# A change to a kernel

A Trainium2 kernel in raw Bass. Each change is traced through the code before it is run; then its result is given, and at the end why.

## The inputs

From the reference program:

~~~python
kernel_name = 'mk_conv_preact_d1_conv_nchw512_r2_c320a2'
_drawn_inputs = setup_inputs
def setup_inputs(seed: int=0):
    np.random.seed(seed)
    _w = jnp.asarray
    def _rec_inputs():
        import jax
        import jax.numpy as jnp
        _gk = jax.random.key(seed)
        x = -9.26e-05 + 0.9999 * jax.random.normal(jax.random.fold_in(_gk, 1), (32, 256, 48, 48), jnp.float32)
        return x
    x = _rec_inputs()
    def _L0_conv_setup():
        import jax, jax.numpy as jnp
        import numpy as np
        K = 3
        M = 4
        key = jax.random.key(seed)
        ks = jax.random.split(key, 10)
        N, C, H, W = (32, 256, 48, 48)
        Cm = C // M
        P = 256
        sc = 0.05
        x = jax.random.normal(ks[0], (N, C, H, W), jnp.float32)
        Wc = jax.random.normal(ks[1], (Cm, C), jnp.float32) * sc
        bc = jax.random.normal(ks[2], (Cm,), jnp.float32) * sc
        Wkk = jax.random.normal(ks[3], (K * K,), jnp.float32) * sc
        bkk = jax.random.normal(ks[4], (K * K,), jnp.float32) * sc
        Wck = jax.random.normal(ks[5], (Cm, 2), jnp.float32) * sc
        bck = jax.random.normal(ks[6], (Cm,), jnp.float32) * sc
        b_ad = jax.random.normal(ks[7], (Cm,), jnp.float32) * sc
        Wf = jax.random.normal(ks[8], (P, Cm), jnp.float32) * sc
        bf = jax.random.normal(ks[9], (P,), jnp.float32) * sc
        return {'x': x, 'Wc': Wc, 'bc': bc, 'Wkk': Wkk, 'bkk': bkk, 'Wck': Wck, 'bck': bck, 'b_ad': b_ad, 'Wf': Wf, 'bf': bf}
    _L0_conv_all = _L0_conv_setup()
    _L0_conv_in = {k: v for k, v in _L0_conv_all.items() if k in ('Wc', 'bc', 'Wkk', 'bkk', 'Wck', 'bck', 'b_ad', 'Wf', 'bf')}
    del _L0_conv_all
    return {'x': x, 'L0_conv_Wc': _L0_conv_in['Wc'], 'L0_conv_bc': _L0_conv_in['bc'], 'L0_conv_Wkk': _L0_conv_in['Wkk'], 'L0_conv_bkk': _L0_conv_in['bkk'], 'L0_conv_Wck': _L0_conv_in['Wck'], 'L0_conv_bck': _L0_conv_in['bck'], 'L0_conv_b_ad': _L0_conv_in['b_ad'], 'L0_conv_Wf': _L0_conv_in['Wf'], 'L0_conv_bf': _L0_conv_in['bf']}
def setup_inputs(seed=0):
    import zlib
    import numpy as np
    out = dict(_drawn_inputs(seed))
    spreads = {}
    factors = {'L0_conv_bc': 4.168,
     'L0_conv_Wkk': 64.0,
     'L0_conv_bkk': 8.0,
     'L0_conv_b_ad': 8.0,
     'L0_conv_bf': 4.329}
    for name, (base, spread) in spreads.items():
        noise = np.random.default_rng([zlib.crc32(name.encode()), seed]).standard_normal(out[name].shape)
        drawn = base * np.exp(spread * noise) if base else spread * noise
        out[name] = jnp.asarray(drawn.astype(out[name].dtype))
    for name, factor in factors.items():
        out[name] = (out[name] * factor).astype(out[name].dtype)
    return out
~~~

## The kernel

This version passes the check below. Parts that the changes do not touch are left out, as marked.

~~~python
from contextlib import ExitStack
import numpy as np
import concourse.bass as bass
import concourse.mybir as mybir
from concourse.alu_op_type import AluOpType as ALU
ACT = mybir.ActivationFunctionType
F32 = mybir.dt.float32
F16 = mybir.dt.float16
BF16 = mybir.dt.bfloat16
I32 = mybir.dt.int32
AX = mybir.AxisListType
P = 128
HALVES = 2
SIDE = 48
PIX = SIDE * SIDE
C = P * HALVES
CM = 64
K = 3
TAPS = K * K
TERMS = 3
BLOCK = SIDE // K
GROUP = 8
EPS = 1e-5
HROWS = SIDE // 2
HPIX = HROWS * SIDE
CHUNKS = 3
CROWS = HROWS // CHUNKS
CPIX = CROWS * SIDE
MAIN_ROWS = 10
MAIN = MAIN_ROWS * SIDE
REST_ROWS = HROWS - 2 * MAIN_ROWS
REST = REST_ROWS * SIDE
STACK_ROWS = 2 * (REST_ROWS + 1)
LEFT = 2
PITCH = LEFT + SIDE + 2
RING = 7
AHEAD = 5
MEAN, NEG = TAPS, TAPS + 1
FEATS = TAPS + 2
SQ = FEATS
STATS = FEATS + 1
ROOM = 16
HPAD = HPIX + ROOM
XN_BOUND = 136.0
F16_SAFE = 30000.0
EXPONENT_BITS = 0x7F800000
BANK = 512
CONV_BANKS = (0, 1)
F_BANK = 2
STATS_BANK = 7
KK_AT = 16
SHARED_AT = 32
SHARED = 4
OUT_UNITS = ((0, 0, 5), (0, 1, 2), (0, 2, 5), (1, 0, 2), (1, 2, 5), (1, 1, SHARED))
AIDED = (0, 3)
DIRECT = (1, 2, 4, 5)
LAST_UNITS = ((0, 2, 2), (1, 2, 5), (0, 0, 2), (0, 1, 5), (1, 0, 0), (1, 1, SHARED))
LAST_AIDED = 2
EARLY = 2
UNAIDED = 1
PIECES = ((0, MAIN, 0), (MAIN, MAIN, HPAD + REST), (2 * MAIN, REST, 2 * MAIN))
def count(images, add, per=1):
    return images * per + add
def wait(eng, sem, images, add=0, per=1):
    if count(images, add, per) > 0:
        eng.wait_ge(sem, count(images, add, per))
CONST_COLS = {
# ... lines 68 to 79 left out
def build(nc, x, consts, out):
    N = x.shape[0]
    assert N > RING
    ctx = ExitStack()
    with ctx:
        def sb(name, shape, dt=F32):
            return ctx.enter_context(nc.sbuf_tensor(name, shape, dt))
        def sem(name):
            return ctx.enter_context(nc.semaphore(name))
        const = sb("const", [P, sum(CONST_COLS.values())])
        first = dict(zip(CONST_COLS, np.cumsum([0, *CONST_COLS.values()]).tolist()))
        def part(name):
            return const[:, first[name]:first[name] + CONST_COLS[name]]
# ... lines 93 to 95 left out
        wft = part("wf_t").rearrange("p (t o) -> p t o", t=HALVES)
# ... lines 97 to 103 left out
        X = sb("X", [P, RING * HALVES * 2 * HPAD + 2 * BLOCK * SIDE])
# ... lines 105 to 114 left out
        dyn_a = sb("dyn_a", [P, TAPS, CM])
        dyn_b = sb("dyn_b", [P, TAPS, CM])
        dyn_hi = sb("dyn_hi", [P, 2, TAPS, CM], F16)
        dyn_lo = sb("dyn_lo", [P, 2, TAPS, CM], F16)
# ... lines 119 to 122 left out
        Y = sb("Y", [P, 2, HPIX])
        ps = ctx.enter_context(nc.psum_tensor("ps", [P, 8, BANK], F32))
# ... lines 125 to 136 left out
        neg_ready = sem("neg_ready")
        squares = sem("squares")
        var_ready = sem("var_ready")
        feats_read = sem("feats_read")
        std_ready = sem("std_ready")
        norm_step = sem("norm_step")
        wcn_ready = sem("wcn_ready")
        relu_ready = sem("relu_ready")
        gains_ready = sem("gains_ready")
        dyn_step = sem("dyn_step")
        dyn_hi_ready = sem("dyn_hi_ready")
        dyn_lo_ready = sem("dyn_lo_ready")
        f_mm = sem("f_mm")
        f_evac = sem("f_evac")
# ... lines 151 to 156 left out
        y_rest = sem("y_rest")
# ... lines 158 to 160 left out
        added = sem("added")
        xd = x.rearrange("n (p t) f -> n p t f", t=HALVES)
        od = out.rearrange("n (p t) f -> n p t f", t=HALVES)
        DYN_STEPS, NORM_STEPS, UNITS = 4, 3, len(OUT_UNITS)
        def inside(i):
            return 0 <= i < N
        def half(u, t):
            return (u * HALVES + t) * 2 * HPAD
        def pixels(u, t):
            at = half(u, t)
            return X[:, at:at + 2 * HPAD].rearrange("p (s f) -> p s f", s=2)[:, :, 0:HPIX]
        def wait_loaded(eng, u, lap, t):
            eng.wait_ge(loaded[u][t], (lap + 1) * 16)
        def squares_known(n):
            return 2 * n + 2 if n <= EARLY else n + EARLY + 3
        def means_known(n):
            return 2 * n + 1 if n <= EARLY + 1 else squares_known(n - 1)
        def aided(n, k):
            return n >= UNAIDED and k in AIDED
        def results(n, k):
            if n < UNAIDED:
                return UNITS * n + k + 1
            before = UNITS * UNAIDED + len(DIRECT) * (n - UNAIDED)
            return before + (DIRECT.index(k) + 1 if n < N - 1 else k + 1 - (k > LAST_AIDED))
        def evacuations(n, k):
            return len(AIDED) * (n - UNAIDED) + (AIDED.index(k) + 1 if n < N - 1 else 1)
        def wait_left(eng, n, k):
            if aided(n, k):
                eng.wait_ge(evacuated, evacuations(n, k))
            else:
                eng.wait_ge(result, results(n, k))
        def wait_last_left(eng, k):
            if k == LAST_AIDED:
                eng.wait_ge(evacuated, evacuations(N - 1, k))
            else:
                eng.wait_ge(result, results(N - 1, k))
        def unit_out(u, t, piece):
            _, width, at = PIECES[piece]
            at += half(u, t)
            pitch = width if piece < 2 else width + ROOM
            return X[:, at:at + 2 * pitch].rearrange("p (b f) -> p b f", b=2)[:, :, 0:width]
        def unit_banks(bank):
            if bank == SHARED:
                return (SHARED, STATS_BANK), SHARED_AT
            return (bank, bank + 1), 0
        def unit_psum(piece, bank):
            (a, b), at = unit_banks(bank)
            return ps[:, a:b + 1:b - a, at:at + PIECES[piece][1]]
        def rest_bank(n):
            return 5 if n == 0 else 4 if n == N - 1 else 3
        def unit_lone(t):
            return lone[:, t, :].rearrange("p (b f) -> p b f", b=2)
        block = ctx.enter_context(nc.Block())
        @block.sync
        def _(sp):
            def load(n, t):
                u, lap = n % RING, n // RING
                wait(sp, stored[u][t], lap, per=16)
                sp.dma_start(pixels(u, t), xd[n, :, t, :].rearrange("p (s f) -> p s f", s=2)) \
                    .then_inc(loaded[u][t], 16)
            def store(n, t):
                sp.wait_ge(result, results(n, 2 if t == 0 else 5))
                if aided(n, 3 * t):
                    sp.wait_ge(added, evacuations(n, 3 * t))
                sp.dma_start(od[n, :, t, :].rearrange("p (s f) -> p s f", s=2), pixels(n % RING, t)) \
                    .then_inc(stored[n % RING][t], 16)
            def store_last(k):
                t, piece, _ = LAST_UNITS[k]
                _, width, _ = PIECES[piece]
                at = (0, PIX - 2 * MAIN, 2 * MAIN)[piece]
                if k == LAST_AIDED:
                    sp.wait_ge(added, evacuations(N - 1, k))
                else:
                    wait_last_left(sp, k)
                sp.dma_start(od[N - 1, :, t, at:at + 2 * width].rearrange("p (b f) -> p b f", b=2),
                             unit_out((N - 1) % RING, t, piece)).then_inc(stored[(N - 1) % RING][t], 16)
            def stack_rows(f, part, n):
                u, lap = n % RING, n // RING
                if inside(n):
                    if part == 0:
                        sp.wait_ge(f_evac, count(n, 1, 2))
                    else:
                        sp.wait_ge(flo_ready, count(n, 1))
                    lanes = slice(CM * part, CM * (part + 1))
                    some = REST_ROWS + 1
                    sp.dma_start(stack[lanes, n % 2, 0:some, :], f[0:CM, n % 2, HROWS + 1 - some:HROWS + 1, :]) \
                        .then_inc(stacked[u], 16)
                    sp.dma_start(stack[lanes, n % 2, some:STACK_ROWS, :], f[CM:P, n % 2, 1:1 + some, :]) \
                        .then_inc(stacked[u], 16)
            load(0, 0)
            load(0, 1)
            sp.dma_start(const[:], consts).then_inc(const_in, 16)
            for n in range(1, AHEAD):
                load(n, 0)
                load(n, 1)
            stack_rows(f_hi, 0, 0)
            stack_rows(f_lo, 1, 0)
            for i in range(N):
                stack_rows(f_hi, 0, i + 1)
                if i + AHEAD < N:
                    load(i + AHEAD, 0)
                    load(i + AHEAD, 1)
                stack_rows(f_lo, 1, i + 1)
                if i > 0:
                    store(i - 1, 0)
                    store(i - 1, 1)
            for k in (0, 1, 3, 2, 4, 5):
                store_last(k)
            for b in range(RING):
                for t in range(HALVES):
                    pieces = len(LAST_UNITS) // HALVES if b == (N - 1) % RING else 1
                    sp.wait_ge(stored[b][t], 16 * (len(range(b, N, RING)) + pieces - 1))
        @block.gpsimd
        def _(pool):
            nc.gpsimd.memset(spare[:], 0.0).then_inc(pads_zero, 1)
            nc.gpsimd.memset(feats[:], 0.0).then_inc(pads_zero, 1)
            nc.gpsimd.memset(f_hi[:], 0.0).then_inc(pads_zero, 1)
            nc.gpsimd.memset(f_lo[:], 0.0).then_inc(pads_zero, 1)
            pool.wait_ge(weights_ready, 1)
            def add_to_x(n, k, t, piece, bank):
                out = unit_out(n % RING, t, piece)
                pool.wait_ge(evacuated, evacuations(n, k))
                nc.gpsimd.tensor_tensor(out, out, unit_lone(t), ALU.add).then_inc(added, 1)
            def add_x(k, n):
                if inside(n) and n < N - 1 and aided(n, k):
                    add_to_x(n, k, *OUT_UNITS[k])
            def add_x_last():
                add_to_x(N - 1, LAST_AIDED, *LAST_UNITS[LAST_AIDED])
            def weight_sums(n):
                u, lap = n % RING, n // RING
                if not inside(n):
                    return
                pool.wait_ge(gains_ready, count(n, 1))
                wait(pool, dyn_lo_ready, n)
                w0 = ck[:, 0:1, :].to_broadcast([P, TAPS, CM])
                w1 = ck[:, 1:2, :].to_broadcast([P, TAPS, CM])
                b0 = ck[:, 2:3, :].to_broadcast([P, TAPS, CM])
                g = pool_g[:, n % 2, :].unsqueeze(2).to_broadcast([P, TAPS, CM])
                s = mean_act[:, n % 2, 0:TAPS].unsqueeze(2).to_broadcast([P, TAPS, CM])
                nc.gpsimd.tensor_tensor(dyn_a[:], w0, g, ALU.mult).then_inc(dyn_step, 1)
                nc.gpsimd.tensor_tensor(dyn_b[:], w1, s, ALU.mult).then_inc(dyn_step, 1)
                pool.wait_ge(dyn_step, count(n, 2, DYN_STEPS))
                nc.gpsimd.tensor_tensor(dyn_a[:], dyn_a[:], dyn_b[:], ALU.add).then_inc(dyn_step, 1)
                pool.wait_ge(dyn_step, count(n, 3, DYN_STEPS))
                nc.gpsimd.tensor_tensor(dyn_a[:], dyn_a[:], b0, ALU.add).then_inc(dyn_step, 1)
            def f_low(n):
                u, lap = n % RING, n // RING
                if inside(n):
                    pool.wait_ge(f_evac, count(n, 2, 2))
                    inner = (slice(None), n % 2, slice(1, 1 + HROWS), slice(LEFT, LEFT + SIDE))
                    nc.gpsimd.tensor_tensor(f_lo[inner], f32[:], f_hi[inner], ALU.subtract) \
                        .then_inc(flo_ready, 1)
            weight_sums(0)
            f_low(0)
            weight_sums(1)
            f_low(1)
            for i in range(1, N):
                add_x(0, i - 1)
                weight_sums(i + 1)
                f_low(i + 1)
                add_x(3, i - 1)
            add_x_last()
        @block.scalar
        def _(act):
            act.wait_ge(pads_zero, 1)
            nc.scalar.activation(spare[:, 1:2], spare[:, 0:1], ACT.Sqrt)
            def leave(n, k, t, piece, bank):
                wait(act, added, evacuations(n, k) - 2)
                act.wait_ge(out_mm, count(n, k + 1, UNITS))
                nc.scalar.activation(unit_lone(t), unit_psum(piece, bank), ACT.Identity,
                                     bias=out_bias[:, t:t + 1]).then_inc(evacuated, 1)
            def unit(k, n):
                if inside(n) and n < N - 1 and aided(n, k):
                    leave(n, k, *OUT_UNITS[k])
            def unit_last():
                leave(N - 1, LAST_AIDED, *LAST_UNITS[LAST_AIDED])
            def y_main_last():
                act.wait_ge(main_mm, N)
                nc.scalar.activation(Y[:, (N - 1) % 2, MAIN:2 * MAIN], ps[:, CONV_BANKS[1], 0:MAIN],
                                     ACT.Identity).then_inc(y_last, 1)
            def square_sum(t, n):
                u, lap = n % RING, n // RING
                if inside(n):
                    act.wait_ge(neg_ready, count(n, 1))
                    wait(act, squares, n, t - 1, HALVES)
                    nc.scalar.activation(unused[:, t], pixels(u, t), ACT.Square,
                                         scale=1.0 / SIDE, bias=neg_mean[:, n % 2, 1:2],
                                         accum_out=feats[:, (n + 1) % 2, t, SQ:SQ + 1]).then_inc(squares, 1)
            def channel_mean(t, n):
                u, lap = n % RING, n // RING
                if inside(n):
                    wait_loaded(act, u, lap, t)
                    wait(act, squares, n, t - 1, HALVES)
                    if n == 0:
                        act.wait_ge(pads_zero, 2)
                    wait(act, feats_read, n, -1)
                    nc.scalar.activation(unused[:, t], pixels(u, t), ACT.Identity, scale=1.0 / PIX,
                                         accum_out=feats[:, n % 2, t, MEAN:MEAN + 1]).then_inc(means, 1)
            def deviation(n):
                u, lap = n % RING, n // RING
                if inside(n):
                    act.wait_ge(var_ready, count(n, 1))
                    nc.scalar.activation(norm[:, n % 2, 1:2], norm[:, n % 2, 0:1], ACT.Sqrt) \
                        .then_inc(std_ready, 1)
            def f_out(n):
                u, lap = n % RING, n // RING
                if not inside(n):
                    return
                act.wait_ge(relu_ready, count(n, 1))
                wait(act, rest_mm, n, -1)
                if n == 0:
                    act.wait_ge(pads_zero, 4)
                act.wait_ge(f_mm, count(n, CHUNKS, CHUNKS))
                src = ps[:, F_BANK:F_BANK + CHUNKS, 0:CPIX].rearrange("p b (r w) -> p b r w", w=SIDE)
                bias = f_bias[:, n % 2:n % 2 + 1]
                rows = f_hi[:, n % 2, 1:1 + HROWS, LEFT:LEFT + SIDE]
                nc.scalar.activation(rows.rearrange("p (b r) w -> p b r w", b=CHUNKS), src, ACT.Relu,
                                     bias=bias).then_inc(f_evac, 1)
                wait(act, flo_ready, n)
                nc.scalar.activation(f32[:].rearrange("p (b r) w -> p b r w", b=CHUNKS), src, ACT.Relu,
                                     bias=bias).then_inc(f_evac, 1)
            def weights_high(n):
                u, lap = n % RING, n // RING
                if inside(n):
                    act.wait_ge(dyn_step, count(n, DYN_STEPS, DYN_STEPS))
                    wait(act, rest_mm, n, -1)
                    nc.scalar.activation(dyn_hi[:, n % 2], dyn_a[:], ACT.Relu).then_inc(dyn_hi_ready, 1)
            channel_mean(0, 0)
            channel_mean(1, 0)
# ... lines 390 to 402 left out
            weights_high(1)
            for i in range(1, EARLY):
                square_sum(0, i + 1)
                square_sum(1, i + 1)
                unit(0, i - 1)
                deviation(i + 1)
                channel_mean(0, i + 2)
                channel_mean(1, i + 2)
                f_out(i + 1)
                unit(3, i - 1)
                weights_high(i + 1)
            square_sum(0, EARLY + 1)
            square_sum(1, EARLY + 1)
            channel_mean(0, EARLY + 2)
            channel_mean(1, EARLY + 2)
            for i in range(EARLY, N):
                unit(0, i - 1)
                deviation(i + 1)
                square_sum(0, i + 2)
                square_sum(1, i + 2)
                f_out(i + 1)
                unit(3, i - 1)
                weights_high(i + 1)
                channel_mean(0, i + 3)
                channel_mean(1, i + 3)
            y_main_last()
            unit_last()
        @block.vector
        def _(dve):
            done = [0]
            def link(ins):
                done[0] += 1
                ins.then_inc(setup_dve, 1)
                dve.wait_ge(setup_dve, done[0])
            def pow2_below(col):
                c = bnd[:, col:col + 1].bitcast(I32)
                link(nc.vector.tensor_scalar(c, c, EXPONENT_BITS, None, ALU.bitwise_and))
            def magnitudes():
                dve.wait_ge(const_in, 16)
                link(nc.vector.scalar_tensor_tensor(out=wc_abs[:], in0=wct[:], scalar=-1.0, in1=wct[:],
                                                    op0=ALU.mult, op1=ALU.max))
                link(nc.vector.scalar_tensor_tensor(out=bc_abs[:], in0=bcr[:], scalar=-1.0, in1=bcr[:],
                                                    op0=ALU.mult, op1=ALU.max))
                link(nc.vector.tensor_reduce(bnd[:, 6:8], kk[:], AX.X, ALU.max, apply_absolute_value=True))
                link(nc.vector.tensor_reduce(bnd[:, 8:11], ck[:], AX.X, ALU.max, apply_absolute_value=True))
            def f_bounds():
                dve.wait_ge(bound_mm, 1)
                link(nc.vector.scalar_tensor_tensor(out=f_bound[:], in0=ps[:, 0, 0:CM], scalar=XN_BOUND, in1=bc_abs[:],
                                                    op0=ALU.mult, op1=ALU.add))
                link(nc.vector.tensor_reduce(bnd[:, 2:3], f_bound[:], AX.X, ALU.max))
                link(nc.vector.tensor_scalar(bnd[:, 3:4], bnd[:, 2:3], 1e-20, 1.0 / F16_SAFE, ALU.max, ALU.mult))
                link(nc.vector.reciprocal(bnd[:, 4:5], bnd[:, 3:4]))
                pow2_below(4)
                link(nc.vector.reciprocal(bnd[:, 5:6], bnd[:, 4:5]))
                link(nc.vector.tensor_scalar(wct[:], wct[:], bnd[:, 4:5], None, ALU.mult))
                link(nc.vector.tensor_scalar(bcs[:], bcs[:], bnd[:, 4:5], None, ALU.mult))
            def weight_bounds():
                link(nc.vector.scalar_tensor_tensor(out=bnd[:, 11:12], in0=bnd[:, 2:3], scalar=bnd[:, 6:7],
                                                    in1=bnd[:, 7:8], op0=ALU.mult, op1=ALU.add))
                link(nc.vector.scalar_tensor_tensor(out=bnd[:, 11:12], in0=bnd[:, 11:12], scalar=bnd[:, 8:9],
                                                    in1=bnd[:, 10:11], op0=ALU.mult, op1=ALU.add))
                link(nc.vector.scalar_tensor_tensor(out=bnd[:, 11:12], in0=bnd[:, 2:3], scalar=bnd[:, 9:10],
                                                    in1=bnd[:, 11:12], op0=ALU.mult, op1=ALU.add))
                link(nc.vector.tensor_scalar(bnd[:, 11:12], bnd[:, 11:12], 1e-20, 1.0 / F16_SAFE, ALU.max, ALU.mult))
                link(nc.vector.reciprocal(bnd[:, 12:13], bnd[:, 11:12]))
                pow2_below(12)
                link(nc.vector.reciprocal(bnd[:, 13:14], bnd[:, 12:13]))
            def scaled_weights():
                dve.wait_ge(bias_mm, 1)
                link(nc.vector.tensor_tensor(out_bias[:], ps[:, 0, CM:CM + HALVES], bfs[:], ALU.add))
                link(nc.vector.tensor_scalar(wft[:], wft[:], bnd[:, 5:6], bnd[:, 13:14], ALU.mult, ALU.mult))
                link(nc.vector.tensor_scalar(kk[:, 0, :], kk[:, 0, :], bnd[:, 5:6], None, ALU.mult))
                link(nc.vector.tensor_scalar(ck[:], ck[:], bnd[:, 12:13], None, ALU.mult))
                link(nc.vector.tensor_scalar(ck[:, 1, :], ck[:, 1, :], bnd[:, 5:6], None, ALU.mult))
                nc.vector.tensor_copy(pst[:, KK_AT:KK_AT + TAPS], kk[:, 1, :]).then_inc(weights_ready, 1)
            def leave(n, k, t, piece, bank):
                dve.wait_ge(out_mm, count(n, k + 1, UNITS))
                out = unit_out(n % RING, t, piece)
                nc.vector.scalar_tensor_tensor(out=out, in0=unit_psum(piece, bank), scalar=out_bias[:, t:t + 1],
                                               in1=out, op0=ALU.add, op1=ALU.add).then_inc(result, 1)
            def unit(k, n):
                if inside(n) and n < N - 1 and not aided(n, k):
                    leave(n, k, *OUT_UNITS[k])
            def unit_last(k):
                leave(N - 1, k, *LAST_UNITS[k])
            def gains(n):
                u, lap = n % RING, n // RING
                if inside(n):
                    dve.wait_ge(f_mm, count(n, 1, CHUNKS))
                    wait(dve, f_evac, n, -2, 2)
                    wait(dve, dyn_step, n, 2 - 2 * DYN_STEPS, DYN_STEPS)
                    proj = ps[:, F_BANK + CHUNKS - 1, CPIX:CPIX + FEATS]
                    nc.vector.tensor_scalar(f_bias[:, n % 2:n % 2 + 1], proj[:, NEG:NEG + 1], bcs[:], None,
                                            ALU.add)
                    nc.vector.tensor_scalar(mean_act[:, n % 2], proj[:, 0:TAPS + 1], bcs[:], 0.0,
                                            ALU.add, ALU.max).then_inc(relu_ready, 1)
                    dve.wait_ge(relu_ready, count(n, 1))
                    nc.vector.scalar_tensor_tensor(out=pool_g[:, n % 2, :], in0=kk[:, 0, :],
                                                   scalar=mean_act[:, n % 2, MEAN:MEAN + 1],
                                                   in1=pst[:, KK_AT:KK_AT + TAPS], op0=ALU.mult, op1=ALU.add) \
                        .then_inc(gains_ready, 1)
            def begin_maxima(t, n):
                if n == 0:
                    dve.wait_ge(pads_zero, 2)
                wait_loaded(dve, n % RING, n // RING, t)
            def outer_maxima(t, n):
                u = n % RING
                if inside(n):
                    begin_maxima(t, n)
                    rows, at = BLOCK * SIDE, half(u, t)
                    pitch = HPAD + HPIX - rows
                    nc.vector.tensor_reduce(
                        feats[:, n % 2, t, 0:4 * K].rearrange("p (k l) -> p k l", k=2)[:, :, 0:K],
                        X[:, at:at + 2 * pitch].rearrange("p (k f) -> p k f", k=2)[:, :, 0:rows]
                        .rearrange("p k (h l w) -> p k l h w", h=BLOCK, l=K),
                        AX.XY, ALU.max).then_inc(maxima, 1)
            def middle_maxima(t, n):
                u = n % RING
                if inside(n):
                    begin_maxima(t, n)
                    rows, at = BLOCK // 2 * SIDE, half(u, t) + BLOCK * SIDE
                    pitch = HPAD - BLOCK * SIDE
                    nc.vector.tensor_reduce(
                        feats[:, n % 2, t, K:2 * K],
                        X[:, at:at + 2 * pitch].rearrange("p (k f) -> p k f", k=2)[:, :, 0:rows]
                        .rearrange("p k (h l w) -> p l k h w", h=BLOCK // 2, l=K),
                        AX.XYZ, ALU.max).then_inc(maxima, 1)
            def maximum(t, n):
                outer_maxima(t, n)
                middle_maxima(t, n)
            def y_main_out(n):
                u, lap = n % RING, n // RING
                if inside(n):
                    dve.wait_ge(main_mm, count(n, 1))
                    banks = 2 if n < N - 1 else 1
                    nc.vector.tensor_copy(Y[:, n % 2, 0:banks * MAIN].rearrange("p (b f) -> p b f", b=banks),
                                          ps[:, 0:banks, 0:MAIN]).then_inc(y_main, 1)
            def y_rest_out(n):
                u, lap = n % RING, n // RING
                if inside(n):
                    dve.wait_ge(rest_mm, count(n, 1))
                    nc.vector.tensor_copy(Y[:, n % 2, 2 * MAIN:HPIX], ps[:, rest_bank(n), 0:REST]) \
                        .then_inc(y_rest, 1)
            def variance(n):
                u, lap = n % RING, n // RING
                if inside(n):
                    dve.wait_ge(stats_mm, squares_known(n))
                    nc.vector.tensor_scalar(norm[:, n % 2, 0:1], pst[:, 1:2], pst[:, 3:4], EPS,
                                            ALU.add, ALU.add).then_inc(var_ready, 1)
            def normalise(n):
                u, lap = n % RING, n // RING
                if inside(n):
                    dve.wait_ge(std_ready, count(n, 1))
                    var, std, r0, e, half = (norm[:, n % 2, q:q + 1] for q in range(5))
                    nc.vector.reciprocal(r0, std).then_inc(norm_step, 1)
                    dve.wait_ge(norm_step, count(n, 1, NORM_STEPS))
                    nc.vector.scalar_tensor_tensor(out=e, in0=r0, scalar=var, in1=r0,
                                                   op0=ALU.mult, op1=ALU.mult).then_inc(norm_step, 1)
                    dve.wait_ge(norm_step, count(n, 2, NORM_STEPS))
                    nc.vector.tensor_scalar(half, e, -0.5, 1.5, ALU.mult, ALU.add).then_inc(norm_step, 1)
                    dve.wait_ge(norm_step, count(n, 3, NORM_STEPS))
                    wait(dve, f_mm, n, -CHUNKS, CHUNKS)
                    nc.vector.tensor_scalar(wcn_t[:, n % 2], wct[:], r0, half, ALU.mult, ALU.mult) \
                        .then_inc(wcn_ready, 1)
            def negate_mean(n):
                u, lap = n % RING, n // RING
                if inside(n):
                    dve.wait_ge(stats_mm, means_known(n))
                    wait(dve, squares, n, -HALVES, HALVES)
                    nc.vector.scalar_tensor_tensor(out=neg_mean[:, n % 2], in0=pst[:, 0:1].to_broadcast([P, 2]),
                                                   scalar=pst[:, 2:3], in1=neg_scale[:],
                                                   op0=ALU.add, op1=ALU.mult).then_inc(neg_ready, 1)
            def features(n):
                u, lap = n % RING, n // RING
                if inside(n):
                    dve.wait_ge(neg_ready, count(n, 1))
                    dve.wait_ge(maxima, count(n, 2 * HALVES, 2 * HALVES))
                    at = half(u, 0)
                    room = X[:, at:at + HALVES * 2 * HPAD].rearrange("p (t s f) -> p t s f", t=HALVES, s=2)
                    nc.vector.tensor_scalar(
                        room[:, :, :, HPIX:HPIX + FEATS],
                        feats[:, n % 2, :, 0:FEATS].unsqueeze(2).to_broadcast([P, HALVES, 2, FEATS]),
                        neg_mean[:, n % 2, 0:1], None, ALU.add).then_inc(feats_read, 1)
            def weights_low(n):
                u, lap = n % RING, n // RING
                if inside(n):
                    dve.wait_ge(dyn_hi_ready, count(n, 1))
                    nc.vector.scalar_tensor_tensor(out=dyn_lo[:, n % 2].rearrange("p k o -> p (k o)"),
                                                   in0=dyn_a[:].rearrange("p k o -> p (k o)"), scalar=0.0,
                                                   in1=dyn_hi[:, n % 2].rearrange("p k o -> p (k o)"),
                                                   op0=ALU.max, op1=ALU.subtract).then_inc(dyn_lo_ready, 1)
            maximum(0, 0)
            maximum(1, 0)
            magnitudes()
            negate_mean(0)
            f_bounds()
            features(0)
            weight_bounds()
            variance(0)
            normalise(0)
            scaled_weights()
            gains(0)
            maximum(0, 1)
            negate_mean(1)
            maximum(1, 1)
            features(1)
            weights_low(0)
            maximum(0, 2)
            variance(1)
            normalise(1)
            y_main_out(0)
            gains(1)
            maximum(1, 2)
            negate_mean(2)
            features(2)
            y_rest_out(0)
            weights_low(1)
            for i in range(1, N - 1):
                middle_maxima(0, i + 2)
                middle_maxima(1, i + 2)
                variance(i + 1)
                if i >= EARLY:
                    negate_mean(i + 2)
                normalise(i + 1)
                unit(0, i - 1)
                unit(1, i - 1)
                gains(i + 1)
                outer_maxima(0, i + 2)
                if i < EARLY:
                    negate_mean(i + 2)
                outer_maxima(1, i + 2)
                features(i + 2)
                unit(2, i - 1)
                unit(3, i - 1)
                y_main_out(i)
                unit(4, i - 1)
                unit(5, i - 1)
                weights_low(i + 1)
                y_rest_out(i)
            unit(1, N - 2)
            y_rest_out(N - 1)
            unit(2, N - 2)
            unit(4, N - 2)
            unit(5, N - 2)
            unit_last(0)
            unit_last(1)
            y_main_out(N - 1)
            for k in (3, 4, 5):
                unit_last(k)
        @block.tensor
        def _(pe):
            def setup():
                pe.wait_ge(const_in, 16)
                for t in range(HALVES):
                    mm = nc.tensor.matmul(ps[:, 0, CM + t:CM + t + 1], wft[0:CM, t, :], bads[0:CM, :],
                                          start=True, stop=True)
                mm.then_inc(bias_mm, 1)
                group_means(0)
                pe.wait_ge(setup_dve, 1)
                for t in range(HALVES):
                    mm = nc.tensor.matmul(ps[:, 0, 0:CM], ones[:], wc_abs[:, t, :],
                                          start=(t == 0), stop=(t == HALVES - 1))
                mm.then_inc(bound_mm, 1)
            def conv_main(term, n):
                u, lap = n % RING, n // RING
                if not inside(n):
                    return
                if term == 0:
                    pe.wait_ge(f_evac, count(n, 1, 2))
                    pe.wait_ge(dyn_hi_ready, count(n, 1))
                    wait(pe, y_main, n)
                    if n == 0:
                        pe.wait_ge(weights_ready, 1)
                else:
                    pe.wait_ge(dyn_lo_ready if term == 1 else flo_ready, count(n, 1))
                w, f = ((dyn_hi, f_hi), (dyn_lo, f_hi), (dyn_hi, f_lo))[term]
                for tap in range(TAPS):
# ... lines 680 to 688 left out
                if term == TERMS - 1:
                    mm.then_inc(main_mm, 1)
            def conv_rest(n):
                u, lap = n % RING, n // RING
                if not inside(n):
                    return
                pe.wait_ge(dyn_lo_ready, count(n, 1))
                if n > 0:
                    pe.wait_ge(f_evac, count(min(n + 1, N - 1), 2, 2))
                if 0 < n < N - 1:
                    wait_left(pe, n - 1, 3)
                pe.wait_ge(stacked[u], (lap + 1) * 64)
                for w, lanes in ((dyn_hi, slice(0, P)), (dyn_lo, slice(0, CM))):
                    for tap in range(TAPS):
                        dy, dx = divmod(tap, K)
                        for h in range(2):
                            r = REST_ROWS * h + dy
                            mm = nc.tensor.matmul(
                                ps[CM * h:CM * (h + 1), rest_bank(n), 0:REST],
                                w[lanes, n % 2, tap, :],
                                stack[lanes, n % 2, r:r + REST_ROWS, LEFT - 1 + dx:LEFT - 1 + dx + SIDE],
                                start=(w is dyn_hi and tap == 0), stop=(w is dyn_lo and tap == TAPS - 1))
                mm.then_inc(rest_mm, 1)
            def project_f(n):
                u, lap = n % RING, n // RING
                if not inside(n):
                    return
                pe.wait_ge(wcn_ready, count(n, 1))
                pe.wait_ge(feats_read, count(n, 1))
                wait(pe, f_evac, n, 0, 2)
                wait(pe, relu_ready, n)
                if inside(n - 3):
                    wait_left(pe, n - 3, 5)
                for c in reversed(range(CHUNKS)):
                    width = CPIX + FEATS if c == CHUNKS - 1 else CPIX
                    if c == 1 and inside(n - 2):
                        wait_left(pe, n - 2, 1)
                    for t in range(HALVES):
                        for h in range(2):
                            at = half(u, t) + HPAD * h + CPIX * c
                            mm = nc.tensor.matmul(ps[CM * h:CM * (h + 1), F_BANK + c, 0:width],
                                                  wcn_t[:, n % 2, t, :], X[:, at:at + width],
                                                  start=(t == 0), stop=(t == HALVES - 1))
                    mm.then_inc(f_mm, 1)
            def product(n, k, t, piece, bank):
                at, width, _ = PIECES[piece]
                banks, col = unit_banks(bank)
                for q in range(2):
                    lanes = slice(CM * q, CM * (q + 1))
                    mm = nc.tensor.matmul(ps[:, banks[q], col:col + width], wft[lanes, t, :],
                                          Y[lanes, n % 2, at:at + width],
                                          start=True, stop=True)
                mm.then_inc(out_mm, 1)
            def unit(k, n):
                if not inside(n) or n == N - 1:
                    return
                f_left = count(min(n + 2, N - 1), 2, 2)
                if k == 0:
                    pe.wait_ge(y_main, count(n, 1))
                    if n == 0:
                        pe.wait_ge(y_rest, 1)
                    else:
                        wait_left(pe, n - 1, 5)
                if k == 1:
                    pe.wait_ge(y_rest, count(n, 1))
                    pe.wait_ge(f_evac, count(n + 1, 2, 2))
                    if n > 0:
                        wait_left(pe, n - 1, 3)
                if k == 2:
                    pe.wait_ge(y_rest, count(n, 1))
                    wait_left(pe, n, 0)
                if k == 3:
                    pe.wait_ge(f_evac, f_left)
                    wait_left(pe, n, 1)
                if k == 4:
                    wait_left(pe, n, 2)
                if k == 5:
                    pe.wait_ge(f_evac, f_left)
                    if n == N - 2:
                        pe.wait_ge(y_rest, N)
                    if n > 0:
                        wait_left(pe, n - 1, 5)
                product(n, k, *OUT_UNITS[k])
            def unit_last(k):
                if k == 0:
                    pe.wait_ge(y_rest, N)
                    wait_left(pe, N - 2, 3)
                if k == 1:
                    wait_left(pe, N - 2, 5)
                if k == 2:
                    pe.wait_ge(y_main, N)
                    wait_last_left(pe, 0)
                if k == 3:
                    pe.wait_ge(y_last, 1)
                    wait_last_left(pe, 1)
                if k == 5:
                    wait_left(pe, N - 2, 5)
                product(N - 1, k, *LAST_UNITS[k])
            def group_means(n):
                pe.wait_ge(means, count(n, HALVES, HALVES))
                wait(pe, gains_ready, n)
                wait(pe, neg_ready, n)
                wait(pe, var_ready, n)
                nc.tensor.matmul(pst[:, 0:3:2], gsum[:], feats[:, n % 2, :, MEAN],
                                 start=True, stop=True).then_inc(stats_mm, 1)
            def group_squares(n):
                pe.wait_ge(squares, count(n, HALVES, HALVES))
                wait(pe, var_ready, n)
                nc.tensor.matmul(pst[:, 1:4:2], gsum[:], feats[:, (n + 1) % 2, :, SQ],
                                 start=True, stop=True).then_inc(stats_mm, 1)
            def group_sums(n):
                if inside(n):
                    pe.wait_ge(squares, count(n, HALVES, HALVES))
                    pe.wait_ge(means, count(min(n + 1, N - 1), HALVES, HALVES))
                    pe.wait_ge(var_ready, count(n - 1, 1))
                    pe.wait_ge(neg_ready, count(n, 1))
                    nc.tensor.matmul(pst[:, 0:4], gsum[:], feats[:, (n + 1) % 2, :, MEAN:SQ + 1:SQ - MEAN],
                                     start=True, stop=True).then_inc(stats_mm, 1)
# ... lines 807 to 849 left out
def kernel(x, L0_conv_Wc, L0_conv_bc, L0_conv_Wkk, L0_conv_bkk, L0_conv_Wck, L0_conv_bck,
# ... lines 851 to 855 left out
    def twice(a, axis):
        return np.concatenate([np.asarray(a)] * 2, axis)
    def every(a):
        return np.broadcast_to(np.asarray(a).reshape(1, -1), (P, np.size(a)))
# ... lines 860 to 878 left out
    args = [nc.dram_tensor(k, a.shape, mybir.dt.from_np(a.dtype), kind="ExternalInput").ap()
            for k, a in arrays.items()]
    out = nc.dram_tensor("out", (n, C, PIX), F32, kind="ExternalOutput").ap()
# ... lines 882 to 885 left out
~~~

## The check

Each version is built for the chip and then run in the instruction-level simulator with its race detector on. The run must end, and the outputs must be finite and agree with the reference within bounds. A version can fail by a data race, a semaphore race, a deadlock, NaN or inf, wrong values, a read of memory that it has not written, or a refusal by the build. The simulator fills memory that was never written with NaN and refuses most reads of bytes that still belong to an earlier tile. The race detector takes semaphore waits and drains, with what follows from them, as order. Queue order serves between TensorE's matmuls and transposes, except in the row-tile case below; on another engine it does not order a compute instruction's write after an earlier compute instruction's read, whatever the distance. It also counts as data races, when nothing orders them, two engines on one PSUM bank and 32-partition quadrant, reads included; two matmuls from different row tiles of one tiling mode into one bank and quadrant; and two Pool instructions in which different Q7 cores both read or both write the same 16 partitions, the cores being counted from each operand's start partition. A wait on an engine's compute instruction covers its earlier compute instructions. Most reads of SBUF or PSUM bytes last written under another tensor's name are refused, padding included.

## Change 1, to the kernel above

~~~diff
--- before.py
+++ after.py
@@ -47,14 +47,14 @@
 BANK = 512
 CONV_BANKS = (0, 1)
 F_BANK = 2
-STATS_BANK = 7
+STATS_BANK = 5
 KK_AT = 16
 SHARED_AT = 32
 SHARED = 4
-OUT_UNITS = ((0, 0, 5), (0, 1, 2), (0, 2, 5), (1, 0, 2), (1, 2, 5), (1, 1, SHARED))
-AIDED = (0, 3)
-DIRECT = (1, 2, 4, 5)
-LAST_UNITS = ((0, 2, 2), (1, 2, 5), (0, 0, 2), (0, 1, 5), (1, 0, 0), (1, 1, SHARED))
+OUT_UNITS = ((0, 0, 6), (0, 1, 2), (0, 2, 6), (1, 2, SHARED), (1, 0, 2), (1, 1, 6))
+AIDED = (0, 4)
+DIRECT = (1, 2, 3, 5)
+LAST_UNITS = ((0, 2, 2), (1, 2, SHARED), (0, 0, 2), (0, 1, 6), (1, 0, 0), (1, 1, SHARED))
 LAST_AIDED = 2
 EARLY = 2
 UNAIDED = 1
@@ -199,15 +199,13 @@
             at += half(u, t)
             pitch = width if piece < 2 else width + ROOM
             return X[:, at:at + 2 * pitch].rearrange("p (b f) -> p b f", b=2)[:, :, 0:width]
-        def unit_banks(bank):
-            if bank == SHARED:
-                return (SHARED, STATS_BANK), SHARED_AT
-            return (bank, bank + 1), 0
+        def unit_at(bank):
+            return SHARED_AT if bank == SHARED else 0
         def unit_psum(piece, bank):
-            (a, b), at = unit_banks(bank)
-            return ps[:, a:b + 1:b - a, at:at + PIECES[piece][1]]
+            at = unit_at(bank)
+            return ps[:, bank:bank + 2, at:at + PIECES[piece][1]]
         def rest_bank(n):
-            return 5 if n == 0 else 4 if n == N - 1 else 3
+            return 6 if n == 0 else 4
         def unit_lone(t):
             return lone[:, t, :].rearrange("p (b f) -> p b f", b=2)
         block = ctx.enter_context(nc.Block())
@@ -220,8 +218,8 @@
                     .then_inc(loaded[u][t], 16)
             def store(n, t):
                 sp.wait_ge(result, results(n, 2 if t == 0 else 5))
-                if aided(n, 3 * t):
-                    sp.wait_ge(added, evacuations(n, 3 * t))
+                if aided(n, AIDED[t]):
+                    sp.wait_ge(added, evacuations(n, AIDED[t]))
                 sp.dma_start(od[n, :, t, :].rearrange("p (s f) -> p s f", s=2), pixels(n % RING, t)) \
                     .then_inc(stored[n % RING][t], 16)
             def store_last(k):
@@ -310,15 +308,26 @@
                     inner = (slice(None), n % 2, slice(1, 1 + HROWS), slice(LEFT, LEFT + SIDE))
                     nc.gpsimd.tensor_tensor(f_lo[inner], f32[:], f_hi[inner], ALU.subtract) \
                         .then_inc(flo_ready, 1)
+            def weights_low(n):
+                u, lap = n % RING, n // RING
+                if inside(n):
+                    pool.wait_ge(dyn_hi_ready, count(n, 1))
+                    nc.gpsimd.scalar_tensor_tensor(out=dyn_lo[:, n % 2].rearrange("p k o -> p (k o)"),
+                                                   in0=dyn_a[:].rearrange("p k o -> p (k o)"), scalar=0.0,
+                                                   in1=dyn_hi[:, n % 2].rearrange("p k o -> p (k o)"),
+                                                   op0=ALU.max, op1=ALU.subtract).then_inc(dyn_lo_ready, 1)
             weight_sums(0)
             f_low(0)
+            weights_low(0)
             weight_sums(1)
             f_low(1)
+            weights_low(1)
             for i in range(1, N):
-                add_x(0, i - 1)
                 weight_sums(i + 1)
                 f_low(i + 1)
-                add_x(3, i - 1)
+                weights_low(i + 1)
+                add_x(0, i - 1)
+                add_x(4, i - 1)
             add_x_last()
         @block.scalar
         def _(act):
@@ -409,7 +418,7 @@
                 channel_mean(0, i + 2)
                 channel_mean(1, i + 2)
                 f_out(i + 1)
-                unit(3, i - 1)
+                unit(4, i - 1)
                 weights_high(i + 1)
             square_sum(0, EARLY + 1)
             square_sum(1, EARLY + 1)
@@ -421,7 +430,7 @@
                 square_sum(0, i + 2)
                 square_sum(1, i + 2)
                 f_out(i + 1)
-                unit(3, i - 1)
+                unit(4, i - 1)
                 weights_high(i + 1)
                 channel_mean(0, i + 3)
                 channel_mean(1, i + 3)
@@ -556,8 +565,7 @@
                     var, std, r0, e, half = (norm[:, n % 2, q:q + 1] for q in range(5))
                     nc.vector.reciprocal(r0, std).then_inc(norm_step, 1)
                     dve.wait_ge(norm_step, count(n, 1, NORM_STEPS))
-                    nc.vector.scalar_tensor_tensor(out=e, in0=r0, scalar=var, in1=r0,
-                                                   op0=ALU.mult, op1=ALU.mult).then_inc(norm_step, 1)
+                    nc.vector.tensor_scalar(e, var, r0, r0, ALU.mult, ALU.mult).then_inc(norm_step, 1)
                     dve.wait_ge(norm_step, count(n, 2, NORM_STEPS))
                     nc.vector.tensor_scalar(half, e, -0.5, 1.5, ALU.mult, ALU.add).then_inc(norm_step, 1)
                     dve.wait_ge(norm_step, count(n, 3, NORM_STEPS))
@@ -583,14 +591,6 @@
                         room[:, :, :, HPIX:HPIX + FEATS],
                         feats[:, n % 2, :, 0:FEATS].unsqueeze(2).to_broadcast([P, HALVES, 2, FEATS]),
                         neg_mean[:, n % 2, 0:1], None, ALU.add).then_inc(feats_read, 1)
-            def weights_low(n):
-                u, lap = n % RING, n // RING
-                if inside(n):
-                    dve.wait_ge(dyn_hi_ready, count(n, 1))
-                    nc.vector.scalar_tensor_tensor(out=dyn_lo[:, n % 2].rearrange("p k o -> p (k o)"),
-                                                   in0=dyn_a[:].rearrange("p k o -> p (k o)"), scalar=0.0,
-                                                   in1=dyn_hi[:, n % 2].rearrange("p k o -> p (k o)"),
-                                                   op0=ALU.max, op1=ALU.subtract).then_inc(dyn_lo_ready, 1)
             maximum(0, 0)
             maximum(1, 0)
             magnitudes()
@@ -606,7 +606,6 @@
             negate_mean(1)
             maximum(1, 1)
             features(1)
-            weights_low(0)
             maximum(0, 2)
             variance(1)
             normalise(1)
@@ -614,12 +613,11 @@
             gains(1)
             maximum(1, 2)
             negate_mean(2)
-            features(2)
             y_rest_out(0)
-            weights_low(1)
             for i in range(1, N - 1):
                 middle_maxima(0, i + 2)
                 middle_maxima(1, i + 2)
+                features(i + 1)
                 variance(i + 1)
                 if i >= EARLY:
                     negate_mean(i + 2)
@@ -631,18 +629,16 @@
                 if i < EARLY:
                     negate_mean(i + 2)
                 outer_maxima(1, i + 2)
-                features(i + 2)
                 unit(2, i - 1)
                 unit(3, i - 1)
                 y_main_out(i)
                 unit(4, i - 1)
                 unit(5, i - 1)
-                weights_low(i + 1)
                 y_rest_out(i)
             unit(1, N - 2)
             y_rest_out(N - 1)
             unit(2, N - 2)
-            unit(4, N - 2)
+            unit(3, N - 2)
             unit(5, N - 2)
             unit_last(0)
             unit_last(1)
@@ -717,8 +713,7 @@
                 pe.wait_ge(feats_read, count(n, 1))
                 wait(pe, f_evac, n, 0, 2)
                 wait(pe, relu_ready, n)
-                if inside(n - 3):
-                    wait_left(pe, n - 3, 5)
+                wait(pe, y_rest, n, -1)
                 for c in reversed(range(CHUNKS)):
                     width = CPIX + FEATS if c == CHUNKS - 1 else CPIX
                     if c == 1 and inside(n - 2):
@@ -732,10 +727,10 @@
                     mm.then_inc(f_mm, 1)
             def product(n, k, t, piece, bank):
                 at, width, _ = PIECES[piece]
-                banks, col = unit_banks(bank)
+                col = unit_at(bank)
                 for q in range(2):
                     lanes = slice(CM * q, CM * (q + 1))
-                    mm = nc.tensor.matmul(ps[:, banks[q], col:col + width], wft[lanes, t, :],
+                    mm = nc.tensor.matmul(ps[:, bank + q, col:col + width], wft[lanes, t, :],
                                           Y[lanes, n % 2, at:at + width],
                                           start=True, stop=True)
                 mm.then_inc(out_mm, 1)
@@ -750,39 +745,37 @@
                     else:
                         wait_left(pe, n - 1, 5)
                 if k == 1:
-                    pe.wait_ge(y_rest, count(n, 1))
                     pe.wait_ge(f_evac, count(n + 1, 2, 2))
                     if n > 0:
-                        wait_left(pe, n - 1, 3)
+                        wait_left(pe, n - 1, 4)
                 if k == 2:
                     pe.wait_ge(y_rest, count(n, 1))
                     wait_left(pe, n, 0)
                 if k == 3:
                     pe.wait_ge(f_evac, f_left)
+                    pe.wait_ge(var_ready, count(min(n + 2, N - 1), 1))
+                    pe.wait_ge(neg_ready, count(min(n + 3, N - 1), 1))
+                    pe.wait_ge(gains_ready, count(min(n + 2, N - 1), 1))
+                if k == 4:
+                    pe.wait_ge(f_evac, f_left)
                     wait_left(pe, n, 1)
-                if k == 4:
+                if k == 5:
                     wait_left(pe, n, 2)
-                if k == 5:
-                    pe.wait_ge(f_evac, f_left)
-                    if n == N - 2:
-                        pe.wait_ge(y_rest, N)
-                    if n > 0:
-                        wait_left(pe, n - 1, 5)
                 product(n, k, *OUT_UNITS[k])
             def unit_last(k):
                 if k == 0:
                     pe.wait_ge(y_rest, N)
+                    wait_left(pe, N - 2, 4)
+                if k == 1:
                     wait_left(pe, N - 2, 3)
-                if k == 1:
-                    wait_left(pe, N - 2, 5)
                 if k == 2:
                     pe.wait_ge(y_main, N)
                     wait_last_left(pe, 0)
                 if k == 3:
                     pe.wait_ge(y_last, 1)
+                    wait_left(pe, N - 2, 5)
+                if k == 5:
                     wait_last_left(pe, 1)
-                if k == 5:
-                    wait_left(pe, N - 2, 5)
                 product(N - 1, k, *LAST_UNITS[k])
             def group_means(n):
                 pe.wait_ge(means, count(n, HALVES, HALVES))
~~~

### Trace

**Step 1. The hunks.**
- Constants: stats bank 7→5. Units 0, 2, 5 take banks 6/7; units 1, 4 take 2/3; unit 3 (piece 2) takes SHARED 4/5 at column 32. Aided units become 0 and 4. LAST_UNITS banks change.
- `unit_banks` becomes `unit_at`; `rest_bank` becomes 6 for n=0 and 4 for every other n.
- `store` follows `AIDED[t]`.
- Pool gains `weights_low`; its `add_x` calls move behind it.
- ACT: `unit(3, …)` becomes `unit(4, …)`.
- DVE: `e` is formed by `tensor_scalar`; `weights_low` is dropped; `features(i + 1)` now follows the middle maxima; the tail runs units 1, 2, 3, 5.
- PE: `project_f` waits on y_rest; the waits of `unit` and `unit_last` are rewritten.

**Step 2. `weights_low` on Pool.** Operands are SBUF only: dyn_a, dyn_hi, dyn_lo. `pool.wait_ge(dyn_hi_ready, count(n, 1))` follows ACT's wait for dyn_step 4n+4, so dyn_a is complete. Could dyn_lo[n % 2] still be in use by image n-2? `weights_high(n)` first waits for rest_mm ≥ n-1, which covers conv_rest(n-2). Overwriting dyn_a for n+1 waits for `dyn_lo_ready` ≥ n+1. Closed. The Trainium skill does not say that GpSimd lacks this operation.

**Step 3. Pool order against ACT.** At i=1 Pool waits for weights_high(2), which ACT issues after unit(4,0). Image 0 has no aided units, so that passes. At i=5, ACT's `leave(4, 4)` waits for added ≥ evacuations-2 = 8-2 = 6. The six additions of images 1 to 3 belong to Pool iterations up to i=4. No cycle there.

**Step 4. `features` and `e`.** features(i+1) waits for maxima 4(i+1)+4. The extra middle maxima of i+2 are later increments of the same engine, so they come on top. At i=1, features(2) needs negate_mean(2), issued before the loop. ACT's channel_mean(i+3) needs feats_read ≥ i+2, which is features(i+1) in DVE's iteration i. The feats slot that middle_maxima(i+2) overwrites was read by features(i) one iteration earlier, and the norm_step waits after it cover that read. `tensor_scalar(e, var, r0, r0, …)` gives var·r0·r0 with two fp32 pointer scalars, which share a dtype as required. All sound.

**Step 5. Banks 6/7 and 2/3.** Unit 0 waits for `wait_left(pe, n - 1, 5)`, unit 2 for unit 0's evacuation, unit 5 for unit 2's result. At n=0, conv_rest(0) in bank 6 is covered by y_rest ≥ 1. Unit 1 waits for unit 4 of n-1 and for f_evac of n+1; unit 4 waits for unit 1. project_f(n) at c==1 waits for unit 1 of n-2, whose product itself followed unit 4 of n-3. The row halves q=0 and q=1 stay in even and odd banks. Closed.

**Step 6. Bank 5, shared by stats and unit 3.** Is DVE still reading pst when unit 3 writes? The unit waits for var_ready of n+2, neg_ready of n+3 and gains_ready of n+2. gains(n+3) needs project_f(n+3), which needs y_rest_out(n+1), which needs conv_rest(n+1), which waits for unit 3 of n. The place of `group_sums` in the PE sequence is left out, so that side cannot be settled from print.

**Step 7. Bank 4, middle trip.** Take n=5. project_f(5) writes chunk 2 in bank 4 after y_rest ≥ 4, so y_rest_out(3) has read. Unit 3 of image 2 was read before conv_rest(3), by `wait_left(pe, n - 1, 3)`. conv_rest(4) waits for f_evac of image 5. Unit 3 of image 4 comes after unit 2, which waited for y_rest ≥ 5, so y_rest_out(4) is done. conv_rest(5) then waits for result of (4,3). In the middle of the run every user of bank 4 is ordered.

**Step 8. Bank 4, last image.** N=32, so N-1=31 and N-2=30. `rest_bank(31)` is 4. The guard reads `if 0 < n < N - 1: wait_left(pe, n - 1, 3)`, so conv_rest(31) does not wait for unit 3 of image 30. Unit 3 of image 30 now also uses bank 4, at columns 32:224, overlapping the rest's columns 0:192.

Formerly bank 4 belonged to unit 5, which had `if n == N - 2: pe.wait_ge(y_rest, N)`. That wait is deleted, and no counterpart appears under k == 3.

DVE's tail is `unit(1, N - 2)`, `y_rest_out(N - 1)`, `unit(2, N - 2)`, `unit(3, N - 2)`. y_rest_out(31) waits for rest_mm ≥ 32 and reads bank 4. Because unit 5 waits for the result of unit 2, and DVE reaches unit 2 only after y_rest_out(31), conv_rest(31) has to be issued before unit 5 of image 30. Two placements concern unit 3.

**Step 9. Conv_rest(31) ahead of unit 3 of image 30.** Does any wait put y_rest_out(31) before unit 3's product? Under k == 3 PE waits for f_evac 64, var_ready 32, neg_ready 32 and gains_ready 32. On DVE those belong to variance(31), negate_mean(31) and gains(31), all issued before y_rest_out(31). Unit 2 waits for y_rest ≥ 31, which is y_rest_out(30), and for ACT's evacuation of unit 0. Unit 1 waits for f_evac and unit 4 of image 29. None reaches y_rest 32. So PE may write bank 4, all four quadrants, while DVE reads y_rest_out(31) from it. TensorE queue order orders only the two writes. The Trainium skill's PSUM page counts a TensorE write and a VectorE read on one bank and quadrant as a collision.

**Step 10. Conv_rest(31) behind unit 3.** Then it overwrites unit 3's unread product, since it does not wait for (30,3). DVE reads unit 3 only after y_rest_out(31), so columns 32:192 would hold convolution sums instead of the product: wrong values. The PE call sequence that decides between the two is left out. DVE's placement of y_rest_out(31) directly after unit 1 of image 30 points to conv_rest(31) being issued around unit 1, hence to step 9.

**Step 11. Last units.** k=0 waits for y_rest 32 and unit 4 of image 30; k=1 for unit 3 of image 30; k=3 for unit 5 of image 30; k=5 for last unit 1. Width 480 from column 32 ends at 512, inside the bank. These are covered, but unit_last(0)'s y_rest wait comes after unit 3 of image 30 and is too late to help.

**Step 12. Weighing.** The fault is the lost `pe.wait_ge(y_rest, N)` when bank 4 passed from unit 5 to unit 3. With the likely PE order it is an unordered DVE read against a PE write in bank 4, which a detector that goes by waits reports whatever the timing. The other order would give wrong values. A pass would need an unseen wait in the left-out sequence. The forecast is a data race in the last images.

Verdict before the run: it fails with a data race (chance of passing: 10 in 100).

### Result

The version was refused by the build.

~~~text
ValueError: I-586: Engine Pool is invalid for TensorScalarPtr instruction. Must be DVE. A scalar_tensor_tensor runs only on the Vector engine (DVE), and the compiler refuses the program. Use nc.vector.scalar_tensor_tensor
  line 875, in kernel: build(nc, *args, out)
  line 271, in build: @block.gpsimd
  line 321, in _: weights_low(0)
  line 315, in weights_low: nc.gpsimd.scalar_tensor_tensor(out=dyn_lo[:, n % 2].rearrange("p k o -> p (k o)"),
~~~

## Trying a fix

The build names line 315, the `nc.gpsimd.scalar_tensor_tensor` in `weights_low`; lines 321, 271 and 875 are its callers. It compiles to a TensorScalarPtr instruction, which is valid on DVE and invalid on Pool. The change moved the function from DVE to Pool and kept its operation, so `weights_low(0)` already fails. Step 2 checked the operands and their order, but wrongly accepted the engine. No other printed Pool line uses this operation.

This repair is to form max(dyn_a, 0) - dyn_hi on Pool with operations it already uses. A fifth `tensor_tensor` in `weight_sums` can clamp dyn_a, leaving ACT's Relu unchanged in value and `weights_low` one subtraction. `f_hi[:, 0, 0, 0:1]` supplies zero: it is cleared at the start, and `f_out` writes only from row 1. Moving the function back to DVE would undo the change's aim.

~~~diff
--- before.py
+++ after.py
@@ -162,5 +162,5 @@
         xd = x.rearrange("n (p t) f -> n p t f", t=HALVES)
         od = out.rearrange("n (p t) f -> n p t f", t=HALVES)
-        DYN_STEPS, NORM_STEPS, UNITS = 4, 3, len(OUT_UNITS)
+        DYN_STEPS, NORM_STEPS, UNITS = 5, 3, len(OUT_UNITS)
         def inside(i):
             return 0 <= i < N
@@ -302,4 +302,8 @@
                 pool.wait_ge(dyn_step, count(n, 3, DYN_STEPS))
                 nc.gpsimd.tensor_tensor(dyn_a[:], dyn_a[:], b0, ALU.add).then_inc(dyn_step, 1)
+                pool.wait_ge(pads_zero, 4)
+                pool.wait_ge(dyn_step, count(n, 4, DYN_STEPS))
+                zero = f_hi[:, 0, 0, 0:1].unsqueeze(2).to_broadcast([P, TAPS, CM])
+                nc.gpsimd.tensor_tensor(dyn_a[:], dyn_a[:], zero, ALU.max).then_inc(dyn_step, 1)
             def f_low(n):
                 u, lap = n % RING, n // RING
@@ -313,8 +317,6 @@
                 if inside(n):
                     pool.wait_ge(dyn_hi_ready, count(n, 1))
-                    nc.gpsimd.scalar_tensor_tensor(out=dyn_lo[:, n % 2].rearrange("p k o -> p (k o)"),
-                                                   in0=dyn_a[:].rearrange("p k o -> p (k o)"), scalar=0.0,
-                                                   in1=dyn_hi[:, n % 2].rearrange("p k o -> p (k o)"),
-                                                   op0=ALU.max, op1=ALU.subtract).then_inc(dyn_lo_ready, 1)
+                    nc.gpsimd.tensor_tensor(dyn_lo[:, n % 2], dyn_a[:], dyn_hi[:, n % 2], ALU.subtract) \
+                        .then_inc(dyn_lo_ready, 1)
             weight_sums(0)
             f_low(0)
~~~

In `weight_sums` and `weights_low` Pool now gets only `tensor_tensor`, and every printed wait on `dyn_step` scales with `DYN_STEPS`, so five steps stay consistent. Small risks are the doubly broadcast zero and the maximum on Pool. The larger risk was hidden by the refusal: steps 8 to 10 leave bank 4 unguarded between `y_rest_out(31)` and unit 3 of image 30. The cure depends on where the left-out sequence issues `conv_rest(31)`, so a data race there is the likelier outcome. Chance of passing: 17 in 100.

The patched version was refused by the build.

~~~text
AssertionError: tensor_tensor on nc.gpsimd: max with in0 dt.float32, in1 dt.float16 and out dt.float32 has no Pool-engine datapath: with a floating-point out the Pool engine runs only pow, or add, subtract and mult on floating-point inputs (neuron-cc: NCC_IBIR766 "the Pool engine only supports pow/add/subtract/mult for float TensorTensor", or NCC_IXCG966 / NCC_IXCG083 when in0 is a 32- or 64-bit integer); use nc.vector.tensor_tensor
  line 877, in kernel: build(nc, *args, out)
  line 271, in build: @block.gpsimd
  line 321, in _: weight_sums(0)
  line 307, in weight_sums: nc.gpsimd.tensor_tensor(dyn_a[:], dyn_a[:], zero, ALU.max).then_inc(dyn_step, 1)
~~~

### A second try, on top of the first

The run shows the first patch fell short. The `scalar_tensor_tensor` is gone, but line 307 gives Pool a floating-point `ALU.max`; for float inputs Pool's `tensor_tensor` has only add, subtract, mult and pow. ACT must therefore clamp, as in `f_out`. `dyn_b` is free once `dyn_step` reaches 4n+4, and the next `weight_sums` waits for `dyn_lo_ready` n+1. ACT's clamp precedes its signal of `dyn_hi_ready`, which covers it. Pool then only subtracts.

Steps 8 to 10 also need mending: `conv_rest(31)` and unit 3 of image 30 share bank 4 without a wait, and DVE reads the rest first. The left-out order may place either first. Issuing `conv_rest(31)` at most once, at the latest before that product, and then waiting for `y_rest` 32 suits both. Before it, `y_rest` 31 protects `y_rest_out(30)`.

~~~diff
--- before.py
+++ after.py
@@ -162,5 +162,5 @@
         xd = x.rearrange("n (p t) f -> n p t f", t=HALVES)
         od = out.rearrange("n (p t) f -> n p t f", t=HALVES)
-        DYN_STEPS, NORM_STEPS, UNITS = 5, 3, len(OUT_UNITS)
+        DYN_STEPS, NORM_STEPS, UNITS = 4, 3, len(OUT_UNITS)
         def inside(i):
             return 0 <= i < N
@@ -302,8 +302,4 @@
                 pool.wait_ge(dyn_step, count(n, 3, DYN_STEPS))
                 nc.gpsimd.tensor_tensor(dyn_a[:], dyn_a[:], b0, ALU.add).then_inc(dyn_step, 1)
-                pool.wait_ge(pads_zero, 4)
-                pool.wait_ge(dyn_step, count(n, 4, DYN_STEPS))
-                zero = f_hi[:, 0, 0, 0:1].unsqueeze(2).to_broadcast([P, TAPS, CM])
-                nc.gpsimd.tensor_tensor(dyn_a[:], dyn_a[:], zero, ALU.max).then_inc(dyn_step, 1)
             def f_low(n):
                 u, lap = n % RING, n // RING
@@ -317,5 +313,5 @@
                 if inside(n):
                     pool.wait_ge(dyn_hi_ready, count(n, 1))
-                    nc.gpsimd.tensor_tensor(dyn_lo[:, n % 2], dyn_a[:], dyn_hi[:, n % 2], ALU.subtract) \
+                    nc.gpsimd.tensor_tensor(dyn_lo[:, n % 2], dyn_b[:], dyn_hi[:, n % 2], ALU.subtract) \
                         .then_inc(dyn_lo_ready, 1)
             weight_sums(0)
@@ -396,4 +392,5 @@
                     act.wait_ge(dyn_step, count(n, DYN_STEPS, DYN_STEPS))
                     wait(act, rest_mm, n, -1)
+                    nc.scalar.activation(dyn_b[:], dyn_a[:], ACT.Relu)
                     nc.scalar.activation(dyn_hi[:, n % 2], dyn_a[:], ACT.Relu).then_inc(dyn_hi_ready, 1)
             channel_mean(0, 0)
@@ -687,8 +684,12 @@
                 if term == TERMS - 1:
                     mm.then_inc(main_mm, 1)
+            rested = []
             def conv_rest(n):
                 u, lap = n % RING, n // RING
-                if not inside(n):
+                if not inside(n) or n in rested:
                     return
+                rested.append(n)
+                if n == N - 1:
+                    pe.wait_ge(y_rest, n)
                 pe.wait_ge(dyn_lo_ready, count(n, 1))
                 if n > 0:
@@ -759,4 +760,7 @@
                     pe.wait_ge(neg_ready, count(min(n + 3, N - 1), 1))
                     pe.wait_ge(gains_ready, count(min(n + 2, N - 1), 1))
+                    if n == N - 2:
+                        conv_rest(N - 1)
+                        pe.wait_ge(y_rest, N)
                 if k == 4:
                     pe.wait_ge(f_evac, f_left)
~~~

Pool's subtraction now has the operand types of `f_low`, fp32 minus fp16 into fp16, and `DYN_STEPS` is four again. In bank 4 the last rest is read before unit 3 of image 30 is written, and DVE's tail already reads in that order. `y_rest` 32 depends on units 0 and 1, issued earlier, so no cycle follows from print. The left-out order of `group_sums` beside unit 3 in bank 5 remains the main risk. Chance of passing: 66 in 100.

The patched version passed the check.

The run confirms that the build takes the Pool subtraction and that the patched version passes; it was not run on a chip. The patch cures the refusal and keeps Pool's subtraction, but moves the clamp to ACT. The first try's "operations it already uses" is false of its own patch: Pool had `ALU.mult`, `ALU.add` and `ALU.subtract`, not `ALU.max`. The second try's "ACT must therefore clamp" is too strong: the message of the refusal names `nc.vector.tensor_tensor`, so DVE could clamp as well. The bank 4 hunks were not tested alone, and they rest on PE calls that are left out, so the run does not show that they were needed.

## Why change 1 failed

An instruction is legal only on an engine that can issue that operation, and the build decides this before any wait or value counts. The rule comes from the message itself. Before the change `weights_low` issued the operation as `nc.vector.scalar_tensor_tensor` in the DVE block, and that choice of engine protected it.

On a chip. The build refuses this version, so no program exists and nothing reaches a chip.

The trace in hindsight. Step 2 went wrong. It checked memories and waits, then took the operation to be legal on Pool because it knew of no rule against it. The printed code gave a warning: every printed `scalar_tensor_tensor` of the passing kernel is on `nc.vector`, while Pool's printed compute uses only `memset` and `tensor_tensor`. That does not prove the refusal, but it marked the new pair of engine and operation as the riskiest, and a build refusal comes before any race. Step 12 was therefore wrong to name a data race as what the check would report.

Steps 8 to 10 named a second fault, in bank 4 at the last image; no run reached it, since both refused versions stopped in the build and the patched version guards the bank. Step 8 left out `conv_rest(31)` against `y_rest_out(30)` in the same bank; the patched version adds a wait for `y_rest` there too.

To carry over. When a change moves an instruction to another engine, check first that the engine may issue that operation with its ALU operators and dtypes; `scalar_tensor_tensor` moved from `nc.vector` to `nc.gpsimd` is refused by the build, however sound its operands and waits are.
